# A change to a kernel

A Trainium2 kernel in Tile. Each change is traced through the code before it is run; then its result is given, and at the end why.

## The inputs

From the reference program:

~~~python
kernel_name = 'mk_macaron_d2_jaxref_r8_8c9dd1'
~~~

The reference program's inputs, by name, type and shape:

~~~text
L0_attn_x: float32 [4, 512, 128]
L0_attn_W_qkv: float32 [128, 3072]
L0_attn_RF: float32 [16, 64, 64]
L0_attn_W_out: float32 [1024, 128]
L0_attn_b_out: float32 [128]
L0_ffn_w_gate: float32 [16, 128]
L0_ffn_w1_e: float32 [16, 64, 128]
L0_ffn_w3_e: float32 [16, 64, 128]
L0_ffn_w2_e: float32 [16, 128, 64]
L0_ffn_w1_s: float32 [128, 128]
L0_ffn_w3_s: float32 [128, 128]
L0_ffn_w2_s: float32 [128, 128]
L1_attn_w_qkv: float32 [128, 3072]
L1_attn_w_o: float32 [1024, 128]
L1_attn_log_p: float32 [16, 1, 1]
L1_attn_log_a: float32 [16, 1, 1]
L1_attn_w1: float32 [32, 32]
L1_attn_b1: float32 [32]
L1_attn_w2: float32 [32, 16]
L1_attn_b2: float32 [16]
L1_ffn_Wg: float32 [128, 512]
L1_ffn_bg: float32 [512]
L1_ffn_Wu: float32 [128, 512]
L1_ffn_bu: float32 [512]
L1_ffn_Wd: float32 [512, 128]
L1_ffn_bd: float32 [128]
L1_ffn_Wq: float32 [128, 512]
L1_ffn_keys: float32 [4, 64, 2, 64]
L1_ffn_down_embed: float32 [512, 128]
L1_ffn_up_embed: float32 [512, 128]
~~~

## The kernel

This version passes the check below. Parts that the changes do not touch are left out, as marked.

~~~python
from contextlib import ExitStack
import numpy as np
import concourse.bass as bass
import concourse.tile as tile
from concourse import mybir
from concourse._compat import with_exitstack
from concourse.masks import make_identity
FP = mybir.dt.float32
AF = mybir.ActivationFunctionType
ALU = mybir.AluOpType
AX = mybir.AxisListType
PSUM = bass.MemoryType.PSUM
DRAM = bass.MemoryType.DRAM
P = 128
NB, SEQ, DIM = 4, 512, 128
NT = NB * SEQ // P
BT = SEQ // P
H, DH = 16, 64
NHP = H // 2
EPS_LN = 1e-5
NE, FE = 16, 64
NG = 4
NCH = NE * FE // P
PH, NK, TK, NX = 4, 64, 8, 512
NXC = NX // P
NEAR, NFAR = TK * NK, TK * TK
ALL = NEAR + NFAR
GQ = 8
XTOP = SEQ - GQ
RW = 640
KW = XTOP + P
GW = XTOP + 20
TW = XTOP + 72
ORDERED = {getattr(mybir.EngineType, e) for e in ("PE", "DVE", "Activation", "Pool")}
MASKED = -1.0e30
LOWEST = -3.0e38
TAKEN = -2.9e38
def bc(ap, axis, n):
    shape = list(ap.shape)
    shape.insert(axis, n)
    return ap.unsqueeze(axis).to_broadcast(shape)
def rows(q):
    a = q % 4 * 2 * H + q // 4
    return slice(a, a + 2 * H - 1, 2)
class Route:
    def __init__(u, net, i, sb, ps, tag, spare=False):
        u.net, u.nc, u.i, u.sb, u.ps, u.tag, u.spare = net, net.nc, i, sb, ps, tag, spare
    def best(u):
        nc, sb = u.nc, u.sb
        u.top8 = sb.tile([P, 2, PH, TK], FP, tag="best", name="best")
        for h in range(PH):
            nc.vector.max(u.top8[:, 1, h, :], u.sim[:, 1, h, :])
            nc.vector.max(u.top8[:, 0, h, :], u.sim[:, 0, h, TK:])
    def near(u):
        nc, sb = u.nc, u.sb
        u.al = sb.tile([P, PH, NEAR + 2 * NFAR], FP, tag="al", name="al")
        for h in range(PH):
            nc.gpsimd.tensor_tensor(
                u.al[:, h, :NEAR].rearrange("p (i j) -> p i j", j=NK),
                bc(u.sim[:, 0, h, :TK], 2, NK),
                bc(u.sim[:, 1, h], 1, TK),
                ALU.add,
            )
    def far(u):
        nc = u.nc
        for k, x in enumerate((u.top8[:, 0], u.sim[:, 0, :, :TK])):
            at = NEAR + k * NFAR
            nc.gpsimd.tensor_tensor(
                u.al[:, :, at : at + NFAR].rearrange("p h (i j) -> p h i j", j=TK),
                bc(x, 3, TK),
                bc(u.top8[:, 1], 2, TK),
                ALU.add,
            )
    def tops(u, *heads):
        if not heads[0]:
            u.top = u.sb.tile([P, PH, TK], FP, tag="top", name="top")
        for h in heads:
            u.nc.vector.max(u.top[:, h, :], u.al[:, h, NEAR:])
        if heads[-1] == PH - 1:
            u.least = u.sb.tile([P, PH], FP, tag="least", name="least")
            u.nc.vector.tensor_scalar(u.least, u.top[:, :, 0], -1.0, None, ALU.mult)
    def replace(u, *heads):
        if not heads[0]:
            u.rep = u.sb.tile([P, PH, ALL], FP, tag="rep", name="rep", bufs=1 if u.spare else 2)
        for h in heads:
            u.nc.vector.match_replace(
                u.rep[:, h, :], u.top[:, h, :], u.al[:, h, :ALL], LOWEST
            )
    def take(u, half):
        for h in (2 * half, 2 * half + 1):
            u.tops(h)
            u.replace(h)
    def norm8(u):
        nc, sb = u.nc, u.sb
        ex = sb.tile([P, PH, TK], FP, tag="ex", name="ex")
        u.z = sb.tile([P, PH], FP, tag="z", name="z")
# ... lines 97 to 105 left out
    def shift(u):
        nc = u.nc
        nc.vector.tensor_tensor(u.z, u.least, u.z, ALU.subtract)
    def exps(u):
        nc = u.nc
        if u.spare:
            u.wt = u.al[:, :, :ALL]
        else:
            u.wt = u.sb.tile([P, PH, ALL], FP, tag="wt", name="wt")
        for h in range(PH):
            nc.scalar.activation(
                u.wt[:, h, :], u.al[:, h, :ALL], AF.Exp, bias=u.z[:, h : h + 1]
            )
    def select(u):
        u.nc.vector.scalar_tensor_tensor(u.wt, u.rep, TAKEN, u.wt, ALU.is_lt, ALU.mult)
    def heads(u):
        nc, sb = u.nc, u.sb
        nc.gpsimd.tensor_tensor(u.wt[:, 0:2], u.wt[:, 0:2], u.wt[:, 2:4], ALU.add)
        u.ws = sb.tile([P, ALL + 1], FP, tag="ws", name="ws", bufs=1 if u.spare else 2)
        nc.gpsimd.tensor_tensor(u.ws[:, :ALL], u.wt[:, 0], u.wt[:, 1], ALU.add)
        x = u.net.xs[u.i]
        nc.gpsimd.tensor_tensor(x, x, u.net.bd, ALU.add)
    def last(u):
        nc = u.nc
        ws = u.ws
        nc.vector.tensor_reduce(
            ws[:, ALL : ALL + 1], ws[:, NEAR - 1 : ALL], AX.X, ALU.add
        )
        nc.vector.tensor_copy(ws[:, NEAR - 1 : NEAR], ws[:, ALL : ALL + 1])
    def turn(u):
        nc, ps = u.nc, u.ps
        u.pw = ps.tile([P, NXC, P], FP, tag=u.tag, name="pw")
        for c in range(NXC):
            nc.tensor.transpose(u.pw[:, c, :], u.ws[:, c * P : (c + 1) * P], u.net.ident)
        u.po = ps.tile([P, DIM], FP, tag=u.tag, name="po")
# ... lines 141 to 148 left out
    def weigh(u):
        nc, sb = u.nc, u.sb
        u.cT = sb.tile([P, NXC, P], FP, tag="cT", name="cT", bufs=1 if u.spare else 2)
        nc.vector.tensor_tensor(u.cT, u.pw, u.sP, ALU.mult)
    def finish(u):
        nc = u.nc
        for c in range(NXC):
            nc.tensor.matmul(
                u.po, u.cT[:, c, :], u.net.up[:, c, :], start=False, stop=(c == NXC - 1)
            )
    def add(u):
        u.net.residual(u.i, u.po, 0.5)
class Net:
    def __init__(self, ctx, tc, t):
        self.tc, self.nc, self.t = tc, tc.nc, t
        nc = self.nc
        const = ctx.enter_context(tc.tile_pool(name="const", bufs=1, reuse_waits="tile"))
        self.const = const
        self.xs, self.pinned = [], False
        self.tokens()
        self.ident = const.tile([P, P], FP, tag="ident", name="ident")
        make_identity(nc, self.ident)
        self.nhalf = const.tile([P, BT], FP, tag="nhalf", name="nhalf")
        nc.vector.memset(self.nhalf, -0.5)
    def tokens(self):
        x_tok = self.t["x"].flatten_outer_dims()
        for i in range(NT):
            xi = self.const.tile([P, DIM], FP, tag=f"x{i}", name=f"x{i}")
            eng = self.nc.sync if i % 2 else self.nc.scalar
            eng.dma_start(xi, x_tok[i * P : (i + 1) * P, :])
            self.xs.append(xi)
    def load(self, pool, name, shape, src, eng=None):
        w = pool.tile(shape, FP, tag=name, name=name)
        ins = (eng or self.nc.sync).dma_start(w, src)
        if self.pinned:
            self.tc.keep_in_program_order(ins)
        return w
    def evac(self, k, out, in_):
        if k % 2:
            self.nc.vector.tensor_copy(out, in_)
        else:
            self.nc.scalar.copy(out, in_)
    def norm_T(self, blk, sb, ps, ps_tag, keep=None):
        return self.norm_T_apply(blk, sb, ps, ps_tag, self.norm_T_stats(blk, sb), keep)
    def norm_T_stats(self, blk, sb):
        nc = self.nc
        st = sb.tile([P, BT, 6], FP, tag="ln_st", name="ln_st")
        mv = sb.tile([P, BT, 2], FP, tag="ln_mv", name="ln_mv")
        for i in range(BT):
            nc.vector.bn_stats(st[:, i, :], self.xs[blk * BT + i])
            nc.vector.bn_aggr(mv[:, i, :], st[:, i, :])
        ve = sb.tile([P, BT], FP, tag="ln_ve", name="ln_ve")
        nc.gpsimd.tensor_scalar(ve, mv[:, :, 1], EPS_LN, None, ALU.add)
        rs = sb.tile([P, BT], FP, tag="ln_rs", name="ln_rs")
        nc.gpsimd.tensor_tensor(rs, ve, self.nhalf, ALU.pow)
        return mv, rs
    def norm_T_apply(self, blk, sb, ps, ps_tag, stats, keep=None, bufs=2):
        nc = self.nc
        mv, rs = stats
        pt = ps.tile([P, SEQ], FP, tag=ps_tag, name="ln_pt")
        for i in range(BT):
            if keep is None:
                xn = sb.tile([P, DIM], FP, tag="ln_xn", name="ln_xn")
# ... lines 212 to 217 left out
        xT = sb.tile([P, SEQ], FP, tag="ln_xT", name="ln_xT", bufs=bufs)
        nc.scalar.copy(xT, pt)
        return xT
    def norm_stats(self, i, sb):
        nc = self.nc
        st = sb.tile([P, 6], FP, tag="lt_st", name="lt_st")
        mv = sb.tile([P, 2], FP, tag="lt_mv", name="lt_mv")
        nc.vector.bn_stats(st, self.xs[i])
        nc.vector.bn_aggr(mv, st)
        rs = sb.tile([P, 1], FP, tag="lt_rs", name="lt_rs")
        nc.gpsimd.tensor_scalar(rs, mv[:, 1:2], EPS_LN, None, ALU.add)
        nc.gpsimd.tensor_tensor(rs, rs, self.nhalf[:, 0:1], ALU.pow)
        return mv, rs
    def norm_apply(self, i, sb, stats):
        mv, rs = stats
        xn = sb.tile([P, DIM], FP, tag="lt_xn", name="lt_xn")
        self.nc.vector.tensor_scalar(xn, self.xs[i], mv[:, 0:1], rs, ALU.subtract, ALU.mult)
        return xn
    def norm_turn(self, xn, sb, ps, tag="mm", bufs=2):
        pt = ps.tile([P, P], FP, tag=tag, name="lt_pt")
        self.nc.tensor.transpose(pt, xn, self.ident)
        xT = sb.tile([P, P], FP, tag="lt_xT", name="lt_xT", bufs=bufs)
        self.nc.scalar.copy(xT, pt)
        return xT
    def spread(self, sb, sd, parts):
        nc = self.nc
        d = sd.tile([NE, SEQ], FP, tag="rows", name="rows")
        for a, rows in parts:
            nc.sync.dma_start(d[rows, :], a)
        w = sb.tile([P, NE // 2, SEQ], FP, tag="spread", name="spread")
        for o in range(2):
            at = d[o::2, :]
            at = bass.AP(at.tensor, at.offset, [[0, DH], *at.ap])
            nc.sync.dma_start(w[o * DH : (o + 1) * DH], at)
        return w
    def residual(self, i, psum, scale):
        self.nc.vector.scalar_tensor_tensor(self.xs[i], psum, scale, self.xs[i], ALU.mult, ALU.add)
    def moe_weights(self, pool):
        t = self.t
        self.wg0 = self.load(pool, "wg0", [P, NE], t["w_gateT"])
        self.w1 = self.load(pool, "w1", [P, NE * FE + P], t["w1T"])
        self.w3 = self.load(pool, "w3", [P, NE * FE + P], t["w3T"], self.nc.scalar)
        self.w2 = self.load(
            pool, "w2", [P, NCH + 1, DIM], t["w2T"].rearrange("(c p) h -> p c h", p=P)
        )
        self.tri = self.load(pool, "tri", [P, NE, NE], t["tri"].partition_broadcast(P))
    def moe(self, between=None):
        nc, tc = self.nc, self.tc
        with (
            tc.tile_pool(name="m_sb", bufs=2, reuse_waits="tile") as sb,
            tc.tile_pool(name="m_d", bufs=2, space=DRAM) as sd,
            tc.tile_pool(name="m_ps", bufs=5, space=PSUM, reuse_waits="tile") as ps,
            tc.tile_pool(name="m_ps1", bufs=1, space=PSUM, reuse_waits="tile") as ps1,
            tc.tile_pool(name="m_po", bufs=2, space=PSUM, reuse_waits="tile") as pso,
        ):
            def gate(blk):
                xT = self.norm_T(blk, sb, ps, "mm")
                pl = ps1.tile([P, BT, NE], FP, tag="gate", name="pl")
# ... lines 276 to 279 left out
                s = sb.tile([P, BT, NE], FP, tag="s", name="s")
                nc.scalar.activation(s, pl, AF.Sigmoid)
                s4 = s.rearrange("p t (g k) -> p (t g) k", k=NE // NG)
                hi = sb.tile([P, BT * NG, 2], FP, tag="hi", name="hi")
                lo = sb.tile([P, BT * NG, 2], FP, tag="lo", name="lo")
                nc.vector.tensor_tensor(hi, s4[:, :, 0:4:2], s4[:, :, 1:4:2], ALU.max)
                nc.vector.tensor_tensor(lo, s4[:, :, 0:4:2], s4[:, :, 1:4:2], ALU.min)
                m1 = sb.tile([P, BT * NG], FP, tag="m1", name="m1")
                m2 = sb.tile([P, BT * NG], FP, tag="m2", name="m2")
                m3 = sb.tile([P, BT * NG], FP, tag="m3", name="m3")
# ... lines 290 to 293 left out
                gs = sb.tile([P, BT, NG], FP, tag="gs", name="gs")
                nc.vector.tensor_tensor(gs.rearrange("p t g -> p (t g)"), m1, m2, ALU.add)
                def rank(v, n, tag):
                    gt = sb.tile([P, BT, n, n], FP, tag=f"gt{tag}", name="gt", bufs=1)
                    eq = sb.tile([P, BT, n, n], FP, tag=f"eq{tag}", name="eq", bufs=1)
                    other, own = bc(v, 2, n), bc(v, 3, n)
                    tri = bc(self.tri[:, :n, :n], 1, BT)
                    nc.vector.tensor_tensor(eq, other, own, ALU.is_equal)
                    nc.gpsimd.tensor_tensor(eq, eq, tri, ALU.mult)
                    nc.vector.tensor_tensor(gt, other, own, ALU.is_gt)
                    nc.gpsimd.tensor_tensor(gt, gt, eq, ALU.add)
                    r = sb.tile([P, BT, n], FP, tag=f"rk{tag}", name="rk")
                    nc.vector.tensor_reduce(r, gt, AX.X, ALU.add)
                    return r
                ok = rank(gs, NG, "g")
                nc.vector.tensor_scalar(ok, ok, 1.5, None, ALU.is_lt)
                mk = sb.tile([P, BT, NE], FP, tag="mk", name="mk")
# ... lines 311 to 316 left out
                w = sb.tile([P, BT, NE], FP, tag="wsel", name="w")
# ... lines 318 to 325 left out
                ws = sb.tile([P, BT], FP, tag="ws", name="ws")
# ... lines 327 to 330 left out
                pc = ps1.tile([NE, SEQ], FP, tag="gate", name="pcT")
                for i in range(BT):
                    nc.tensor.transpose(pc[:, i * P : (i + 1) * P], w[:, i, :], self.ident)
                cT = sb.tile([NE, SEQ], FP, tag="cT", name="cT")
                nc.vector.tensor_copy(cT, pc)
                return xT, self.spread(sb, sd, [(cT, slice(0, NE))])
            def experts(blk, xT, cw):
                hT = sb.tile([P, NCH + 1, SEQ], FP, tag="hT", name="hT")
                for c in range(NCH + 1):
                    pg = ps.tile([P, SEQ], FP, tag="mm", name="pg")
                    nc.tensor.matmul(pg, self.w1[:, c * P : (c + 1) * P], xT, start=True, stop=True)
                    pu = ps.tile([P, SEQ], FP, tag="mm", name="pu")
                    nc.tensor.matmul(pu, self.w3[:, c * P : (c + 1) * P], xT, start=True, stop=True)
                    g = sb.tile([P, SEQ], FP, tag="g", name="g", bufs=4)
# ... lines 345 to 350 left out
                for i in range(BT):
                    po = pso.tile([P, DIM], FP, tag="po", name="po")
# ... lines 353 to 367 left out
    def linear_loads(self, pool):
        t = self.t
        self.wqkT = self.load(
            pool, "wqkT", [P, 2 * NHP, DIM], t["W_qkT"].rearrange("(c p) i -> p c i", p=P)
        )
        self.rf = self.load(pool, "rf", [P, NHP, DH], t["RFp"])
        self.wvT = self.load(pool, "wvT", [P, NHP, DIM], t["W_vT"].rearrange("(c p) i -> p c i", p=P))
        self.wout = self.load(
            pool, "wout", [P, NHP, DIM], t["W_out"].rearrange("(c p) o -> p c o", p=P)
        )
    def linear_fold(self, pool):
        nc, tc = self.nc, self.tc
        self.wf = wf = pool.tile([P, 2, H * DH], FP, tag="wf", name="wf")
        self.wvo = wvo = pool.tile([P, NHP, 2, DIM], FP, tag="wvo", name="wvo")
        self.bout = self.load(pool, "bout", [P, DIM], self.t["b_out"].partition_broadcast(P))
        self.tiny = pool.tile([P, 1], FP, tag="tiny", name="tiny")
        nc.vector.memset(self.tiny, 1e-6)
        with tc.tile_pool(name="af_ps", bufs=4, space=PSUM, reuse_waits="tile") as ps:
            for s in range(2):
                for odd in range(2):
                    r = slice(odd * DH, (odd + 1) * DH)
                    pf = ps.tile([P, NHP, DH], FP, tag="pf", name="pf")
# ... lines 390 to 399 left out
                    pw = ps.tile([P, NHP // 2, DIM], FP, tag="pf", name="pw")
# ... lines 401 to 406 left out
    def linear_attn(self):
        nc, tc, wf = self.nc, self.tc, self.wf
        with (
            tc.tile_pool(name="a_w", bufs=1, reuse_waits="tile") as wp,
            tc.tile_pool(name="a_sb", bufs=2, reuse_waits="tile") as sb,
            tc.tile_pool(name="a_d", bufs=2, space=DRAM) as sd,
            tc.tile_pool(name="a_ps", bufs=5, space=PSUM, reuse_waits="tile") as ps,
            tc.tile_pool(name="a_po", bufs=3, space=PSUM, reuse_waits="tile") as pso,
        ):
            kbs = []
            for j in range(2):
                kb = wp.tile([P, NHP, 32], FP, tag=f"kb{j}", name=f"kb{j}")
                nc.gpsimd.memset(kb, 0.0)
                kbs.append(kb)
            def features(b):
                xn = sb.tile([P, BT, DIM + 1], FP, tag="xn", name="xn")
# ... lines 423 to 427 left out
                phk = sb.tile([P, BT, H * DH], FP, tag="phk", name="phk", bufs=1)
                for i in range(BT):
                    for half in range(2):
                        cols = slice(half * SEQ, (half + 1) * SEQ)
                        pk = ps.tile([P, SEQ], FP, tag="mm", name="pk")
# ... lines 433 to 439 left out
                phq = sb.tile([P, NHP, SEQ], FP, tag="phq", name="phq")
                for c in range(NHP):
                    pq = ps.tile([P, SEQ], FP, tag="mm", name="pq")
# ... lines 443 to 447 left out
                U = sb.tile([P, NHP, DIM + 1], FP, tag="U", name="U")
                c0 = 0
                for k, n in enumerate((3, 3, 2)):
                    pu = pso.tile([P, n, DIM + 1], FP, tag="po", name="pu")
# ... lines 452 to 469 left out
                pd = pso.tile([P, SEQ], FP, tag="po", name="pd")
# ... lines 471 to 481 left out
                rd = sb.tile([P, SEQ], FP, tag="rd", name="rd")
# ... lines 483 to 490 left out
            def output(b, phq, U, rn):
                UT = sb.tile([P, NHP, P], FP, tag="UT", name="UT", bufs=1)
                M = sb.tile([P, NHP, DIM], FP, tag="M", name="M")
                for half in range(2):
                    cs = range(half * 4, half * 4 + 4)
                    pt = ps.tile([P, 4, P], FP, tag="mm", name="pt")
# ... lines 497 to 499 left out
                    pm = ps.tile([P, 4, DIM], FP, tag="mm", name="pm")
# ... lines 501 to 515 left out
                for i in range(BT):
                    py = pso.tile([P, DIM], FP, tag="po", name="py")
# ... lines 518 to 530 left out
    def peer_weights(self, pool, soon):
        t, nc = self.t, self.nc
        D = NX
# ... lines 534 to 542 left out
        self.wsim = pool.tile([P, 2 * PH * NK], FP, tag="wsim", name="wsim")
        self.wqT = self.load(soon, "wqT", [P, PH, DIM], t["WqT"].rearrange("(c p) i -> p c i", p=P))
        self.kT = self.load(soon, "keysT", [P, PH, NK], t["keysT"])
    def peer_fold(self):
        nc, tc = self.nc, self.tc
        with tc.tile_pool(name="pf_ps", bufs=1, space=PSUM, reuse_waits="tile") as ps:
            for odd in range(2):
                r = slice(odd * NK, (odd + 1) * NK)
                pm = ps.tile([P, PH, NK], FP, tag=f"pm{odd}", name="pm")
                for k in range(PH):
                    nc.tensor.matmul(
                        pm[:, k, :], self.wqT[r, k, :], self.kT[r, k, :], start=True, stop=True
                    )
                dst = self.wsim.rearrange("p (k o n) -> p k o n", o=2, n=NK)
                nc.vector.tensor_copy(dst[:, :, odd, :], pm)
    def peer(self, then):
        nc, tc = self.nc, self.tc
        with (
            tc.tile_pool(name="p_sb", bufs=2, reuse_waits="tile") as sb,
            tc.tile_pool(name="p_ps", bufs=4, space=PSUM, reuse_waits="tile") as ps,
            tc.manual_schedule(engines=ORDERED),
        ):
            blocks = {}
            class Block:
                def __init__(u, blk):
                    u.blk, u.sims = blk, []
                    u.stats = self.norm_T_stats(blk, sb)
                def norm(u):
                    u.xT = self.norm_T_apply(u.blk, sb, ps, "mm", u.stats, bufs=1)
                    u.hT = sb.tile([P, NXC, SEQ], FP, tag="hT", name="hT")
                    u.sP = sb.tile([P, NXC, SEQ], FP, tag="sP", name="sP")
                def quarter(u, c):
                    pq = ps.tile([P, 2 * PH * NK], FP, tag="mm", name="psim")
# ... lines 576 to 578 left out
                    sim = sb.tile([P, 2, PH, NK], FP, tag="sim", name="sim", bufs=4)
# ... lines 580 to 582 left out
                    pg = ps.tile([P, SEQ], FP, tag="mm", name="pg")
                    nc.tensor.matmul(pg, self.wg[:, cols], u.xT, start=True, stop=True)
                    pd = ps.tile([P, SEQ], FP, tag="mm", name="pd")
                    nc.tensor.matmul(pd, self.downT[:, cols], u.xT, start=True, stop=True)
                    pu = ps.tile([P, SEQ], FP, tag="mm", name="pu")
                    nc.tensor.matmul(pu, self.wu[:, cols], u.xT, start=True, stop=True)
                    g = sb.tile([P, SEQ], FP, tag="g", name="g")
# ... lines 590 to 601 left out
            for i in range(-3, NT + 3):
# ... lines 603 to 625 left out
                a.best()
                e.add()
                f.stats(i - 1)
                a.near()
# ... lines 630 to 643 left out
                f.values_in(i - 2)
                if part == 1 and 0 < blk + 1 < NB:
                    blocks[blk + 1] = Block(blk + 1)
                if part == BT - 1 and 0 < blk + 1 < NB:
                    blocks[blk + 1].norm()
                d.last()
    def attn_weights(self, pool, first):
        t, nc = self.t, self.nc
        self.aw = self.load(first, "aw", [P, 3 * H * DH], t["a_w_qkv"])
        self.awo = self.load(pool, "awo", [P, NHP, DIM], t["a_w_o"].rearrange("(c p) o -> p c o", p=P))
        self.cos = self.load(first, "cos", [P, SEQ], t["cosT"])
        self.sin = self.load(first, "sin", [P, SEQ], t["sinT"])
        H2 = 2 * H
        self.w1s = pool.tile([P, H2], FP, tag="w1s", name="w1s")
        self.b1 = pool.tile([P, 1], FP, tag="b1", name="b1")
# ... lines 659 to 662 left out
        self.w2b = pool.tile([P, H, 2], FP, tag="w2b", name="w2b")
# ... lines 664 to 666 left out
    def distances(self, pool, sb, sd, keep):
        nc, t = self.nc, self.t
        self.kz = pool.tile([P, KW], FP, tag="kz", name="kz")
        R = RW // P * H
        lp = sb.tile([R, 2], FP, tag="lp", name="lp")
        b2 = sb.tile([R, 1], FP, tag="b2", name="b2")
# ... lines 673 to 675 left out
        def log1p(out, y, n, tag):
            u = sb.tile([R, n], FP, tag=f"u{tag}", name="u")
            d = sb.tile([R, n], FP, tag=f"d{tag}", name="d")
            nc.vector.tensor_scalar(u, y, 1.0, None, ALU.add)
            nc.vector.tensor_scalar(d, u, -1.0, 1e-30, ALU.add, ALU.max)
            nc.vector.reciprocal(d, d)
            nc.vector.tensor_tensor(d, d, y, ALU.mult)
            nc.scalar.activation(u, u, AF.Ln)
            nc.vector.tensor_tensor(out, u, d, ALU.mult)
        ab = sb.tile([R, 2], FP, tag="ab", name="ab")
        nc.vector.tensor_scalar(ab, lp, -1.0, None, ALU.mult)
        nc.vector.tensor_tensor(ab, ab, lp, ALU.min)
        nc.scalar.activation(ab, ab, AF.Exp)
        sp = sb.tile([R, 2], FP, tag="sp", name="sp")
        log1p(sp, ab, 2, "s")
        pos = sb.tile([R, 2], FP, tag="pos", name="pos")
        nc.vector.tensor_scalar_max(pos, lp, 0.0)
        nc.vector.tensor_tensor(sp, sp, pos, ALU.add)
        nc.vector.tensor_scalar(y, y, sp[:, 1:2], None, ALU.mult)
        r = sb.tile([R, P], FP, tag="r", name="r")
        log1p(r, y, P, "r")
        nc.vector.tensor_scalar(r, r, sp[:, 0:1], -1.0, ALU.mult, ALU.mult)
        r2 = sb.tile([R, P], FP, tag="r2", name="r2")
        nc.vector.tensor_scalar(r2, r, b2, None, ALU.add)
        nc.gpsimd.memset(r2[SEQ // P * H :, :], MASKED)
        rows1 = sd.tile([H, RW], FP, tag="rows1", name="rows1")
        rows2 = sd.tile([H, RW], FP, tag="rows2", name="rows2")
# ... lines 703 to 707 left out
        self.near = keep.tile([4, H, TW], FP, tag="near", name="near")
        for q in range(4):
            nc.sync.dma_start(self.near[q], rows1[:, 3 - q : 3 - q + TW])
    def peer_and_scores(self, sd):
        nc, tc = self.nc, self.tc
        with (
            tc.tile_pool(name="q_1", bufs=1, reuse_waits="tile") as s1,
            tc.tile_pool(name="q_sb", bufs=2, reuse_waits="tile") as sb,
            tc.tile_pool(name="q_s", bufs=4, reuse_waits="tile") as ss,
            tc.tile_pool(name="q_ps2", bufs=2, space=PSUM, reuse_waits="tile") as ps2,
        ):
            kT = {}
            class Tile:
                def __init__(u, n):
                    u.n, (u.b, u.ib) = n, divmod(n, BT)
                    u.J = (u.ib + 1) * P
                    u.stats = self.norm_stats(n, sb)
                def norm(u):
                    u.xn = self.norm_apply(u.n, sb, u.stats)
                def turned(u, ps):
                    u.xT = self.norm_turn(u.xn, sb, ps)
                def rotate(u, s, ps):
                    if not s:
                        dst = u.q = s1.tile([P, 4, 2, P], FP, tag="q", name="q")
                    else:
                        if not u.ib:
                            kT[u.b] = s1.tile([P, 4, 2, SEQ], FP, tag="k", name="k")
# ... lines 735 to 738 left out
                    for i in range(2):
                        p = ps.tile([P, 2, 2, P], FP, tag="mm", name="p")
# ... lines 741 to 749 left out
                        t1 = ss.tile([P, 2, 2, P], FP, tag="t1", name="t1", bufs=2)
                        t2 = ss.tile([P, 2, 2, P], FP, tag="t2", name="t2", bufs=2)
                        flat = [x.rearrange("p t a i -> p (t a) i") for x in (t1, t2, p)]
                        nc.vector.tensor_tensor(flat[0], flat[2], cos, ALU.mult)
                        nc.vector.tensor_tensor(flat[1], flat[2], sin, ALU.mult)
                        u.ts.append((t1, t2))
                def rotated(u, s):
                    for i, (t1, t2) in enumerate(u.ts):
                        to = u.dst[:, 2 * i : 2 * i + 2]
                        nc.gpsimd.tensor_tensor(to[:, :, 0], t1[:, :, 0], t2[:, :, 1], ALU.subtract)
                        nc.gpsimd.tensor_tensor(to[:, :, 1], t1[:, :, 1], t2[:, :, 0], ALU.add)
                def values_in(u, ps):
                    v = ss.tile([P, H * DH], FP, tag="st", name="v")
                    for half in range(2):
                        pv = ps.tile([P, SEQ], FP, tag="mm", name="pv")
                        w = slice((4 + half) * SEQ, (5 + half) * SEQ)
                        nc.tensor.matmul(pv, u.xT, self.aw[:, w], start=True, stop=True)
                        nc.scalar.copy(v[:, half * SEQ : (half + 1) * SEQ], pv)
                    u.v = sd.tile([P, H * DH], FP, tag="V", name="V")
                    nc.sync.dma_start(u.v, v)
                def scores(u, t):
                    J = u.J
                    if not t:
                        u.S = sd.tile([P, H, SEQ], FP, tag="S", name="S")
                    u.pq = pq = [ps2.tile([P, 2, SEQ], FP, tag="two", name="pq") for _ in range(2)]
# ... lines 775 to 785 left out
                def copies(u, t):
                    J = u.J
                    for o in range(2):
                        st = ss.tile([P, 2, SEQ], FP, tag="st", name="st")
                        x = u.pq[o][:, :, :J]
                        nc.scalar.mul(st[:, :, :J], x, DH**-0.5)
                        h = 4 * t + 2 * o
                        nc.sync.dma_start(u.S[:, h : h + 2, :J], st[:, :, :J])
            self.tiles = []
            class Then:
                def __init__(u, ps):
                    u.ps = ps
                def stats(u, n):
                    if 0 <= n < NT:
                        self.tiles.append(Tile(n))
                def norm(u, n):
                    if 0 <= n < NT:
                        self.tiles[n].norm()
                def turned(u, n):
                    if 0 <= n < NT:
                        self.tiles[n].turned(u.ps)
                def rotate(u, n, s):
                    if 0 <= n < NT:
                        self.tiles[n].rotate(s, u.ps)
                def rotated(u, n, s):
                    if 0 <= n < NT:
                        self.tiles[n].rotated(s)
                def scores(u, n, t):
                    if 0 <= n < NT:
                        self.tiles[n].scores(t)
                def copies(u, n, t):
                    if 0 <= n < NT:
                        self.tiles[n].copies(t)
                def values_in(u, n):
                    if 0 <= n < NT:
                        self.tiles[n].values_in(u.ps)
            self.peer(Then)
    def attn(self, out):
        nc, tc = self.nc, self.tc
        with (
            tc.tile_pool(name="t_1", bufs=1, reuse_waits="tile") as s1,
            tc.tile_pool(name="t_sb", bufs=2, reuse_waits="tile") as sb,
            tc.tile_pool(name="t_f", bufs=10, reuse_waits="tile") as sf,
            tc.tile_pool(name="t_e", bufs=2, reuse_waits="tile") as se,
            tc.tile_pool(name="t_d", bufs=4, space=DRAM) as sd,
            tc.tile_pool(name="t_ph", bufs=1, space=PSUM, reuse_waits="tile") as psh,
            tc.tile_pool(name="t_ps", bufs=4, space=PSUM, reuse_waits="tile") as ps,
            tc.manual_schedule(engines=ORDERED),
        ):
            vs = {}
            class Pair:
                def __init__(u, unit, g0):
                    u.unit, u.t, u.g0, u.n = unit, unit.t, g0, (4, 2, 1, 1)[unit.t.ib]
                    g1 = g0 + 2 * u.n - 1
                    u.gs = [g1 - k for k in range(2 * u.n)]
                    u.q0 = unit.q0 + g1 * GQ
                    u.J = u.t.ib * P + u.q0 + GQ
                    u.off = XTOP - u.t.ib * P - u.q0
                def load_hidden(u):
                    J, m = u.J, 4 * u.n
                    w = rows4.pop(0)
                    rows4.append(w)
                    if u.n == 1:
                        if w not in fixed:
                            fixed.append(w)
                            x = self.near
                            nc.sync.dma_start(
                                w[1::2],
                                bass.AP(x.tensor, x.offset, [[TW, 4 * H], [0, m], [1, GW]]),
                            )
                        x, to = u.t.S[u.q0 + 4 : u.q0 + 8], w[0::2, 0, u.off : u.off + J]
                        nc.sync.dma_start(
                            bass.AP(to.tensor, to.offset, [to.ap[0], [GW + 4, m], [1, J]]),
                            bass.AP(
                                x.tensor, x.offset, [[SEQ, 4 * H], [-4 * H * SEQ, m], [1, J]]
                            ),
                        )
                        ats = [u.off + 4 * s for s in range(m)]
                        u.G = [w[:, s : s + 1, a : a + J] for s, a in enumerate(ats)]
                        return
                    if w in fixed:
                        fixed.remove(w)
                    G = w.rearrange("p m j -> p (m j)")[:, : 4 * SEQ]
                    G = G.rearrange("p (m j) -> p m j", m=m)
                    for x, at, step in (
                        (u.t.S[u.q0 + 4 : u.q0 + 8], 0, -4 * H * SEQ),
                        (self.near[:, :, u.off :], u.off, 4),
                    ):
                        kind = int(step > 0)
                        pitch = (SEQ, TW)[kind]
                        nc.sync.dma_start(
                            G[kind::2, :, :J],
                            bass.AP(x.tensor, x.offset, [[pitch, 4 * H], [step, m], [1, J]]),
                        )
                    u.G = [G.rearrange("p (n s) w -> p s n w", s=4)[:, s, :, :J] for s in range(4)]
                def load(u):
                    J, m = u.J, 2 * u.n
                    u.F = sf.tile([P, m, SEQ // u.n], FP, tag="F", name="F")
                    for half in range(2):
                        x = u.t.S[u.q0 + 4 * half : u.q0 + 4 * half + 4]
                        nc.sync.dma_start(
                            u.F[half::2, :, :J],
                            bass.AP(
                                x.tensor, x.offset, [[SEQ, 4 * H], [-GQ * H * SEQ, m], [1, J]]
                            ),
                        )
                def masks(u):
                    J = u.J
                    base = self.kz[:, u.off : u.off + J]
                    win = bass.AP(base.tensor, base.offset, [base.ap[0], [GQ, 2 * u.n], [1, J]])
                    nc.gpsimd.tensor_tensor(u.F[:, :, :J], u.F[:, :, :J], win, ALU.add)
                    if J < u.t.J:
                        nc.gpsimd.memset(u.F[:, :, J : u.t.J], 0.0)
                def mix1(u, busy):
                    J, n, u.busy = u.J, u.n, busy
                    ph = psh.tile([P, 4, n, SEQ // n], FP, tag="four", name="ph")
                    for x in range(4):
                        for r in range(4):
                            at = slice(32 * r, 32 * (r + 1))
                            nc.tensor.matmul(
                                ph[32 * x : 32 * (x + 1), r, :, :J],
                                self.w1s[at],
                                u.G[x ^ 1][at],
                                start=True,
                                stop=True,
                                tile_position=(32 * r, 32 * x),
                            )
                    u.ht = sb.tile([P, 4, n, SEQ // n], FP, tag="ht", name="ht")
                    u.x, ht = ph[:, :, :, :J], u.ht[:, :, :, :J]
                    if busy:
                        nc.vector.tensor_copy(ht, u.x)
                        u.x = ht
                def gelu(u):
                    nc.scalar.activation(u.ht[:, :, :, : u.J], u.x, AF.Gelu, bias=self.b1)
                def mix2(u):
                    J = u.J
                    pf = [ps.tile([P, u.n, SEQ // u.n], FP, tag="one", name="pf") for _ in range(2)]
# ... lines 923 to 934 left out
                    for k, g in enumerate(u.gs):
                        F = u.F[:, k, :J]
                        nc.vector.tensor_tensor_reduce(
# ... lines 938 to 941 left out
                            -LOWEST,
                            ALU.add,
                            ALU.min,
                            mn[:, g : g + 1],
                        )
                def exps(u):
                    mn, sm = u.unit.mn, u.unit.sm
                    for k, g in enumerate(u.gs):
                        F = u.F[:, k, : u.J]
                        nc.scalar.activation(
                            F,
                            F,
                            AF.Exp,
                            bias=mn[:, g : g + 1],
                            scale=-1.0,
                            accum_out=sm[:, g : g + 1],
                        )
                def turn(u):
                    nj, m = u.t.ib + 1, 2 * u.n
                    if not u.g0:
                        wT = s1.tile([P, BT * H * DH], FP, tag="wT", name="wT")
# ... lines 963 to 966 left out
                    for j0 in range(0, nj, j1):
                        js = range(j0, min(j0 + j1, nj))
                        for s0 in range(0, m, w):
                            pt = ps.tile([P, SEQ], FP, tag="one", name="pt")
# ... lines 971 to 987 left out
            class Unit:
                def __init__(u, t, q0):
                    u.t, u.q0, u.nq = t, q0, P if t.ib < 2 else P // 2
                    u.ng = u.nq // GQ
                    u.mn = sb.tile([P, u.ng], FP, tag="mn", name="mn", bufs=3)
                    u.parts = [Pair(u, g) for g in range(0, u.ng, (8, 4, 2, 2)[t.ib])]
                def softmax(u):
                    u.sm = sb.tile([P, u.ng], FP, tag="sm", name="sm", bufs=2)
                    for p in u.parts:
                        p.exps()
                def invert(u):
                    nc.vector.reciprocal(u.sm, u.sm)
                def norms(u):
                    pn = ps.tile([u.ng, P], FP, tag="one", name="pn")
                    nc.tensor.transpose(pn, u.sm, self.ident)
                    sT = sb.tile([u.ng, H, 2, 4], FP, tag="sT", name="sT")
                    nc.vector.tensor_copy(sT, pn.rearrange("g (r h q) -> g h q r", h=H, q=2))
                    d = sd.tile([H, u.nq], FP, tag="sd", name="sd")
# ... lines 1006 to 1008 left out
                    u.rn = sb.tile([P, NHP, u.nq], FP, tag="rn", name="rn")
# ... lines 1010 to 1013 left out
                def values(u):
                    nj, nq = u.t.ib + 1, P // 2
                    if not u.q0:
                        u.t.aT = s1.tile([P, NHP, P], FP, tag="aT", name="aT")
                    for x in range(0, u.nq, nq):
                        po = ps.tile([P, NHP, nq], FP, tag="one", name="po")
# ... lines 1020 to 1036 left out
            def project(t):
                py = ps.tile([P, DIM], FP, tag="one", name="py")
                for c in range(NHP):
                    nc.tensor.matmul(
                        py,
                        t.aT[:, c, :],
                        self.awo[:, c, :],
                        start=(c == 0),
                        stop=(c == NHP - 1),
                    )
                self.residual(t.n, py, 1.0)
            rows4 = [s1.tile([P, 4, GW], FP, tag=f"rows4_{k}", name="rows4") for k in range(3)]
            fixed = []
            class Experts(Route):
                def __init__(u, i):
                    Route.__init__(u, self, i, se, ps, "one", True)
                    u.stats = self.norm_stats(i, se)
                def norm(u):
                    u.xn = self.norm_apply(u.i, se, u.stats)
                def turned(u):
                    u.xT = self.norm_turn(u.xn, se, ps, "one", 4)
                def keys(u):
                    pq = ps.tile([P, 2 * PH * NK], FP, tag="one", name="psim")
                    nc.tensor.matmul(pq, u.xT, self.wsim, start=True, stop=True)
                    u.sim = se.tile([P, 2, PH, NK], FP, tag="sim", name="sim", bufs=1)
                    nc.scalar.copy(u.sim.rearrange("p a h k -> p (a h k)"), pq)
                def dense(u):
                    u.pd = pd = psh.tile([P, 4, NXC, P], FP, tag="four", name="pd")
# ... lines 1065 to 1073 left out
                    u.sP = se.tile([P, NXC, P], FP, tag="sP", name="sP", bufs=1)
                    u.hT = se.tile([P, NXC, P], FP, tag="hT", name="hT", bufs=1)
# ... lines 1076 to 1080 left out
                def gate(u):
                    for c in range(NXC):
                        nc.vector.scalar_tensor_tensor(
                            u.hT[:, c, :],
                            u.pd[:, 2, c, :],
                            self.bu[:, c : c + 1],
                            u.hT[:, c, :],
                            ALU.add,
                            ALU.mult,
                        )
                def store(u):
                    nc.sync.dma_start(out[u.i * P : (u.i + 1) * P, :], self.xs[u.i])
                    stored.append(u.i)
            units = [Unit(t, q) for t in self.tiles for q in range(0, P, P if t.ib < 2 else P // 2)]
            pairs = [p for u in units for p in u.parts]
            todo, middle, weights, late, stored = {}, {}, {}, {}, []
            def at(k, f, *a):
                todo.setdefault(k, []).append((f, a))
            waiting, mixed, turns = list(pairs), {}, []
            ready, routed, last_u = [], None, None
            dense, turned, busy, k = -1, 0, False, 0
            def load(n):
                if n < len(pairs):
                    pairs[n].load_hidden()
                    pairs[n].load()
            def values_of(t):
                v = s1.tile([P, H * DH], FP, tag="v", name="v", bufs=6)
                nc.sync.dma_start(v, t.v)
                vs[t.n] = v
            def finished(t):
                u = Experts(t.n)
                at(k + 1, u.norm)
                end(k + 1, u.turned)
                end(k + 4, ready.append, u)
            def end(k, f, *a):
                late.setdefault(k, []).append((f, a))
            def run(todo):
                for f, a in todo.pop(k, ()):
                    f(*a)
            load(0)
            load(1)
            waiting[0].masks()
            while len(stored) < NT:
                if waiting and dense != k:
                    load(len(pairs) - len(waiting) + 2)
                second = mixed.pop(k - 2, None)
                if second and second is second.unit.parts[0] and not second.unit.q0:
                    values_of(second.t)
                if second and not second.busy:
                    second.mix2()
                run(todo)
                if turns and turns[0][1] <= k:
                    p = turns.pop(0)[0]
                    p.turn()
                    if p is p.unit.parts[-1]:
                        n = max(k + 1, p.unit.end + 5)
                        at(n, p.unit.values)
                        if p.unit.q0 + p.unit.nq == P:
                            at(n + 1, project, p.t)
                            end(n + 1, finished, p.t)
                run(middle)
                if second and second.busy:
                    second.mix2()
                first = None
                if dense == k:
                    last_u.dense()
                    middle.setdefault(k + 1, []).insert(0, (last_u.gate, ()))
                elif waiting:
                    first = waiting.pop(0)
                    first.mix1(busy)
                    mixed[k], busy = first, False
                run(weights)
                if first:
                    first.gelu()
                    if waiting:
                        waiting[0].masks()
                run(late)
                full = second.unit if second and second is second.unit.parts[-1] else None
                experts = fresh = None
                if routed and k >= routed.soonest and (full or not waiting and not mixed):
                    experts, routed = routed, None
                busy = busy or full is not None or experts is not None
                if not routed and ready:
                    routed = fresh = ready.pop(0)
                    fresh.soonest = k + 4
                    fresh.keys()
                if experts:
                    nc.scalar.preload_act_table_set("natural_log_exp_and_others")
                    experts.norm8()
                if full:
                    full.softmax()
                    full.end = k + int(experts is not None)
                    late.setdefault(full.end + 2, []).insert(0, (full.invert, ()))
                    at(full.end + 3, full.norms)
                    if dense == k + 1 and waiting:
                        dense = k + 2
                    turns.extend((p, k + 2) for p in full.parts)
                if experts:
                    u = last_u = experts
                    dense, turned = (k + 3 if waiting else max(k + 1, turned)), k + 7
                    weights[k + 1] = [(u.replace, (2, 3)), (u.shift, ()), (u.exps, ())]
                    end(k + 4, u.select)
                    end(k + 4, u.heads)
                    end(k + 6, u.last)
                    middle.setdefault(k + 7, []).extend(
                        (g, ()) for g in (u.turn, u.weigh, u.finish)
                    )
                    end(k + 7, u.add)
                    at(k + 11, u.store)
                if fresh:
                    u = fresh
                    end(k + 1, u.near)
                    at(k + 2, u.best)
                    end(k + 2, u.far)
                    end(k + 3, u.tops, 0, 1, 2, 3)
                    end(k + 4, u.replace, 0, 1)
                k += 1
@with_exitstack
def net(ctx: ExitStack, tc: tile.TileContext, t: dict, out: bass.AP):
    nc = tc.nc
    n = Net(ctx, tc, t)
    aw = ctx.enter_context(tc.tile_pool(name="aw", bufs=1, reuse_waits="tile"))
    pw = ctx.enter_context(tc.tile_pool(name="pw", bufs=1, reuse_waits="tile"))
    nd = ctx.enter_context(tc.tile_pool(name="nd", bufs=1, space=DRAM))
    projections = ExitStack()
    qw = projections.enter_context(
        tc.tile_pool(name="qw", bufs=1, side="right", reuse_waits="tile")
    )
    with tc.tile_pool(name="mw", bufs=1, reuse_waits="tile") as mw:
        n.moe_weights(mw)
        with (
            tc.tile_pool(name="lw", bufs=1, reuse_waits="tile") as lw,
            tc.tile_pool(name="k_sb", bufs=1, reuse_waits="tile") as ks,
            tc.tile_pool(name="k_d", bufs=1, space=DRAM) as kd,
        ):
            def between(ps):
                n.pinned = True
                n.distances(aw, ks, kd, nd)
                n.linear_loads(lw)
                n.peer_weights(pw, mw)
                n.attn_weights(aw, qw)
                n.pinned = False
            n.moe(between)
            n.linear_fold(mw)
# ... lines 1225 to 1227 left out
    with tc.tile_pool(name="sd", bufs=NT, space=DRAM) as sd:
# ... lines 1229 to 1231 left out
def rope_tables():
    f = np.float32
    inv = f(1.0) / np.power(f(10000.0), np.arange(0, DH, 2, dtype=f) / f(DH))
    ang = np.outer(np.arange(SEQ, dtype=f), inv).astype(f).T
    return np.concatenate([np.cos(ang)] * 4), np.concatenate([np.sin(ang)] * 4)
def laid_out(i):
    def cat(*a):
        return np.concatenate(a, axis=1)
# ... lines 1240 to 1271 left out
def kernel(**inputs):
    import concourse.bacc as bacc
    from concourse.bass_utils import run_bass_kernel_spmd as run
    nc = bacc.Bacc("TRN2", target_bir_lowering=False, num_devices=1)
    arrays, t = {}, {}
    for name, a in laid_out({k: np.asarray(v) for k, v in inputs.items()}).items():
        arrays[f"in_{name}_dram"] = a
        dt = mybir.dt.from_np(a.dtype)
        t[name] = nc.dram_tensor(f"in_{name}_dram", a.shape, dt, kind="ExternalInput").ap()
    out = nc.dram_tensor("out_0_dram", (NB, SEQ, DIM), FP, kind="ExternalOutput").ap()
# ... lines 1282 to 1286 left out
~~~

## The check

Each version is built for the chip and then run in the instruction-level simulator with its race detector on. The run must end, and the outputs must be finite and agree with the reference within bounds. A version can fail by a data race, a semaphore race, a deadlock, NaN or inf, wrong values, a read of memory that it has not written, or a refusal by the build. The simulator fills memory that was never written with NaN and refuses most reads of bytes that still belong to an earlier tile. Tile gives a tile its slot at its first write; tiles of one tag take their slots in the order in which the code first writes them, while other ready work may be reordered; a deadlock over slots is found when the kernel is built.

## Change 1, to the kernel above

~~~diff
--- before.py
+++ after.py
@@ -1098,7 +1098,7 @@
                 todo.setdefault(k, []).append((f, a))
             waiting, mixed, turns = list(pairs), {}, []
             ready, routed, last_u = [], None, None
-            dense, turned, busy, k = -1, 0, False, 0
+            dense, turned, burst, due, busy, k = -1, 0, -9, 0, False, 0
             def load(n):
                 if n < len(pairs):
                     pairs[n].load_hidden()
@@ -1110,8 +1110,8 @@
             def finished(t):
                 u = Experts(t.n)
                 at(k + 1, u.norm)
-                end(k + 1, u.turned)
-                end(k + 4, ready.append, u)
+                end(k + 2 if waiting else k + 1, u.turned)
+                end(k + 3 if waiting else k + 1, ready.append, u)
             def end(k, f, *a):
                 late.setdefault(k, []).append((f, a))
             def run(todo):
@@ -1123,7 +1123,7 @@
             while len(stored) < NT:
                 if waiting and dense != k:
                     load(len(pairs) - len(waiting) + 2)
-                second = mixed.pop(k - 2, None)
+                second = mixed.pop(k, None)
                 if second and second is second.unit.parts[0] and not second.unit.q0:
                     values_of(second.t)
                 if second and not second.busy:
@@ -1148,7 +1148,8 @@
                 elif waiting:
                     first = waiting.pop(0)
                     first.mix1(busy)
-                    mixed[k], busy = first, False
+                    due = max(due + 1, k + (3 if k in (burst + 1, burst + 2) else 2))
+                    mixed[due], busy = first, False
                 run(weights)
                 if first:
                     first.gelu()
@@ -1162,7 +1163,7 @@
                 busy = busy or full is not None or experts is not None
                 if not routed and ready:
                     routed = fresh = ready.pop(0)
-                    fresh.soonest = k + 4
+                    fresh.soonest = k + (5 if waiting else 4)
                     fresh.keys()
                 if experts:
                     nc.scalar.preload_act_table_set("natural_log_exp_and_others")
@@ -1176,16 +1177,18 @@
                         dense = k + 2
                     turns.extend((p, k + 2) for p in full.parts)
                 if experts:
-                    u = last_u = experts
-                    dense, turned = (k + 3 if waiting else max(k + 1, turned)), k + 7
+                    u, burst = experts, k
+                    last_u = u
+                    dense, turned = (k + 3 if waiting else max(k + 1, turned)), k + (7 if waiting else 5)
                     weights[k + 1] = [(u.replace, (2, 3)), (u.shift, ()), (u.exps, ())]
-                    end(k + 4, u.select)
-                    end(k + 4, u.heads)
-                    end(k + 6, u.last)
-                    middle.setdefault(k + 7, []).extend(
+                    n = 0 if waiting else 1
+                    end(k + 4 - n, u.select)
+                    end(k + 4 - n, u.heads)
+                    end(k + 6 - 2 * n, u.last)
+                    middle.setdefault(k + 7 - 2 * n, []).extend(
                         (g, ()) for g in (u.turn, u.weigh, u.finish)
                     )
-                    end(k + 7, u.add)
+                    end(k + 7 - 2 * n, u.add)
                     at(k + 11, u.store)
                 if fresh:
                     u = fresh
~~~

### Trace

1. The diff, in its order.
 - Init: adds `burst = -9` and `due = 0`; plain Python integers.
 - `finished`: moves `turned` to k+2 or k+1 and `ready.append` to k+3 or k+1. This touches the se tags `lt_xn` and `lt_xT` and PSUM tag `one`.
 - `mixed.pop(k, None)` replaces `pop(k - 2, None)`; the key is now the trip at which `mix2` runs.
 - After `mix1`: `due = max(due + 1, k + (3 if k in (burst + 1, burst + 2) else 2))`. This lengthens the life of tag `ht` (pool t_sb, bufs=2) and of `F` (bufs=10).
 - `fresh.soonest`: k+5 while `waiting`.
 - Burst: `burst = k`; tail times of `select`, `heads`, `last`, `turn`, `weigh`, `finish` and `add` shift by n when nothing waits.
 No shape, operand or engine of an instruction changes; only emission order does.

2. Names. `u, burst = experts, k` runs at the level of `attn`, where `burst` is initialised, and so does the `due` line; neither sits in a nested function. The reused `n` is the loop's own integer, and `load` and `finished` take their own arguments. No unbound name.

3. Can two pairs share one key in `mixed`? `due` rises by at least 1 for each pair, and is at least k+2, so each key is new and still ahead. Every pair is popped once, in order. Closed by `max(due + 1, ...)`.

4. Units. `range(0, u.ng, (8, 4, 2, 2)[t.ib])` with ng = 16, 16, 8, 8 gives 2, 4, 4, 4 pairs per unit, with two units per tile for ib 2 and 3. Batch 0: U0 pairs 0-1 (T0), U1 2-5 (T1), U2 6-9 and U3 10-13 (T2), U4 14-17 and U5 18-21 (T3). Batch 1 begins U6 22-23 (T4), U7 24-27 (T5).

5. First trips. Pair p has `mix1` at k=p and is due at p+2. U0 is full at 3; turns fall at 5 and 6; `values` at max(7, 8)=8; `project` and `finished` at 9; ready at 12. At k=12 T0 is fresh, soonest 17. U1 is full at 7, turns at 9-12, `values` 13, `finished` 14, T1 ready at 17. U2 is full at 11, turns 13-16. U3 is full at 15, turns 17-20, `values` 21, `finished` 22, T2 ready at 25. Fullness at 15 is before 17, so no burst there.

6. First burst. U4's last pair 17 pops at k=19, and 19 >= 17, so T0 bursts: `burst=19`, `dense=22`. T1 becomes fresh at 19 with soonest 24. Pair 19 is due 21; pair 20 (k=20) due 23; pair 21 (k=21) due 24; k=22 is dense and emits no `mix1`; pair 22 (k=23) is due 25.
 `ht` use: at 21 pair 19 leaves before pair 21 enters; at 23 pair 20 leaves before pair 22 enters. Two live at most. The empty trip 22 absorbs the one-trip delay, so this burst keeps within bufs=2.

7. Second burst. At k=24 pair 21 pops; it is the last of U5, so `full` is set, and T1's soonest is 24, so it bursts: `burst=24`, `dense=27`. In the same trip pair 23 got `mix1`, due max(26, 26)=26. `full.end = 25`, so `late[27]` holds U5's `invert` and `at(28, full.norms)` is set. `busy` becomes True.
 - k=25: pair 22 pops (first of U6). Pair 24 runs `mix1(True)` and is due 28. `busy` becomes False.
 - k=26: pair 23 pops. It is the last of the two-pair U6, so `full` is set. Pair 25 runs `mix1(False)`, due 29. Then `if dense == k + 1 and waiting: dense = k + 2` moves dense from 27 to 28, and `busy` is True again.

8. Question: what absorbs the delay now that trip 27 is not dense? At k=27 no key 27 exists in `mixed`, so nothing pops. `waiting` is nonempty, so pair 26 runs `mix1(True)`. Pairs 24 (due 28) and 25 (due 29) still own both `ht` slots: `u.ht = sb.tile(... tag="ht")` in a pool of bufs=2 with no override. Pair 26's first write is `nc.vector.tensor_copy(ht, u.x)` on VectorE, and it needs pair 24's slot, which is held until pair 24's `mix2` has read it on TensorE.

9. Could that merely be a stall? It depends on what TensorE does before `mix2` of pair 24. That pair is busy, so at k=28 `if second and not second.busy` skips it, and it is emitted after `run(todo)`, the turn and `run(middle)`. `todo[28]` contains U5's `norms`, whose printed line is `nc.tensor.transpose(pn, u.sm, self.ident)`. That reads `u.sm` after `nc.vector.reciprocal(u.sm, u.sm)`, emitted by `run(late)` at k=27, which comes after `first.mix1(busy)` in the same trip.

10. The cycle under `manual_schedule(engines=ORDERED)`, which lists PE and DVE.
 - VectorE: `tensor_copy` into pair 26's `ht` waits for pair 24's `mix2`; the reciprocal stands behind it.
 - TensorE: U5's transpose in `norms` waits for that reciprocal; pair 24's `mix2` stands behind it.
 Neither queue can advance. The Trainium skill's PSUM page says the VectorE queue is strict FIFO, and that TensorE's matmuls start and complete in program order, with only weight loads pulled ahead; nothing on the chip steps around the block either.

11. Check of the same trips with the old key. Pair 24 (k=25) would leave at k=27 before pair 26's `mix1`, even when busy, since busy `mix2` is emitted just before the `mix1` branch. So the old order had two `ht` tiles live here; the added third trip is what opens the cycle.

12. Remaining places, briefly. `F` has ten slots, and one extra trip of life is not needed to decide anything. The `n` shifts in the tail act only when `waiting` is empty: `select` at k+3 still follows `exps` at k+1, and `heads` follows `select` in the same list. `turn` at k+5 follows `last` at k+4. The evacuations inside `Pair.turn` and `mix2` are partly left out and are not needed for the finding.

13. Weighing. The tail moves keep their producer order, and tile dependencies are tracked, so races and stale reads look unlikely. The `ht` cycle at trips 27 and 28 follows from integer bookkeeping and printed lines alone, on every schedule that keeps the PE and DVE orders. The forecast is that slot assignment finds a deadlock when the kernel is built.

Verdict before the run: it deadlocks (chance of passing: 4 in 100).

### Result

The version deadlocked.

~~~text
DeadlockException: Deadlock detected!
Tile ht_8443 (needed by I-8444, InstTensorCopy from kernel.py::916) is waiting for a slot of tag 'ht' (without tag= or offset=, a tile's tag is its name) of pool 't_sb' (bufs=2); all of that tag's slots are held by ht_8286, ht_8373.
Tile F_8590 (needed by I-8591, InstDMACopy from kernel.py::886) is waiting for a slot of tag 'F' (without tag= or offset=, a tile's tag is its name) of pool 't_f' (bufs=10); all of that tag's slots are held by F_7682, F_7738, F_7807, F_7867, F_8036, F_8108, F_8179, F_8306, F_8402, F_8522.
Tile v_8824 (needed by I-8825, InstDMACopy from kernel.py::1108) is waiting for a slot of tag 'v' (without tag= or offset=, a tile's tag is its name) of pool 't_1' (bufs=6); all of that tag's slots are held by v_6617, v_6724, v_6936, v_7528, v_8182, v_8450.
If the tiles on a line above must be live at the same time, raise bufs= for their tag or give some of them another tag.
  line 1285, in kernel: with tile.TileContext(nc) as tc:
~~~

## Trying a fix

Steps 7 to 10 found this: `ht_8443` at line 916 is pair 26's copy, and `ht_8286` and `ht_8373` are pairs 24 and 25. The `F` and `v` waits likely follow. The empty trip must stay at `burst + 3`, so the postponement of `dense` has to go.

~~~diff
--- before.py
+++ after.py
@@ -1174,6 +1174,4 @@
                     late.setdefault(full.end + 2, []).insert(0, (full.invert, ()))
                     at(full.end + 3, full.norms)
-                    if dense == k + 1 and waiting:
-                        dense = k + 2
                     turns.extend((p, k + 2) for p in full.parts)
                 if experts:
~~~

Trip 27 becomes the dense one. Pair 26 then runs `mix1` at 28, after pair 24's `mix2` in that trip, so two `ht` tiles live at most; every burst while pairs wait gets this pattern. The new risk is `dense` directly after a softmax, but `sP` and `hT` were last used at trip 26. By count `F` reaches exactly ten, with no spare. Left-out evacuations could still hide a second cycle, yet a pass is likelier. Chance of passing: 77 in 100.

The patched version passed the check.

The build and the run confirm that keeping trip 27 dense cures the fault; no chip ran it. Change 1 stays whole, and what goes is the spacing between a softmax and the following dense trip. "has to go" is too strong: a third `ht` slot was not tried. That `sP` and `hT` "were last used at trip 26" guesses partly at left-out lines. The pass shows no `F` deadlock, but not the count of ten.

## Why change 1 failed

The three-trip arm of `due` counts on an empty trip at `burst + 3`, while `if dense == k + 1 and waiting: dense = k + 2` could move that trip away. The order under `manual_schedule(engines=ORDERED)` then decides the case: it turns a wait for a slot into a cycle between two queues. The passing kernel had the same two lines, but `mixed.pop(k - 2, None)` gave every pair two trips, so no empty trip was needed to free a slot.

On a chip. The build stops while the instructions are being ordered, so no program exists and nothing reaches a chip.

The trace in hindsight. Steps 7 to 10 decided it, and their trips recount. The message confirms step 8: a tensor copy wanting a third `ht`.

Step 1 is false in "shift by n": only `select` and `heads` shift by n; `last`, `turn`, `weigh`, `finish` and `add` shift by 2n, as its own step 12 uses for `turn` and `last`. Its "only emission order does" is also false: the bursts move, so a different pair gets `busy` (pair 24 where the old trips give pair 23), and with it the VectorE copy and the input of `gelu`.

That `mix2` is the reader which frees `ht` rests on partly left-out lines; the pass of the patched version agrees with it. Step 12 left `F` open: in the failing build `F` was exhausted too, likely because `turn` of pair 20 sat behind the blocked `norms`. The trace does not explain the `v` line either. Both waits are gone in the patched version, so they were likely followers of the `ht` cycle.

To carry over. When a change lets a tile live one trip longer and counts on an empty trip to absorb it, check every line that can move that empty trip, then compare the live tiles with `bufs` and follow the ordered queues for a cycle.
